# A change to a kernel

A Trainium2 kernel in raw Bass. Each change is traced through the code before it is run; then its result is given, and at the end why.

## The inputs

From the reference program:

~~~python
kernel_name = 'mk_seq_postln_d2_jaxref_r8_da7a6e'
~~~

The reference program's inputs, by name, type and shape:

~~~text
L0_attn_x: float32 [2, 2048, 128]
L0_attn_ln_g: float32 [128]
L0_attn_ln_b: float32 [128]
L0_attn_f_in_w: float32 [512, 128]
L0_attn_f_conv_w: float32 [256, 4]
L0_attn_f_conv_b: float32 [256]
L0_attn_f_xproj_w: float32 [96, 256]
L0_attn_f_dt_w: float32 [256, 64]
L0_attn_f_dt_b: float32 [256]
L0_attn_f_Alog: float32 [256, 16]
L0_attn_f_D: float32 [256]
L0_attn_f_out_w: float32 [128, 256]
L0_attn_b_in_w: float32 [512, 128]
L0_attn_b_conv_w: float32 [256, 4]
L0_attn_b_conv_b: float32 [256]
L0_attn_b_xproj_w: float32 [96, 256]
L0_attn_b_dt_w: float32 [256, 64]
L0_attn_b_dt_b: float32 [256]
L0_attn_b_Alog: float32 [256, 16]
L0_attn_b_D: float32 [256]
L0_attn_b_out_w: float32 [128, 256]
L0_ffn_router_w: float32 [128, 8]
L0_ffn_up_w: float32 [7, 128, 512]
L0_ffn_gate_w: float32 [7, 128, 512]
L0_ffn_down_w: float32 [7, 512, 128]
L0_ffn_shared_up_w: float32 [128, 512]
L0_ffn_shared_gate_w: float32 [128, 512]
L0_ffn_shared_down_w: float32 [512, 128]
L1_attn_w_qkv: float32 [128, 512]
L1_attn_b_qkv: float32 [512]
L1_attn_w_g: float32 [128, 256]
L1_attn_b_g: float32 [256]
L1_attn_w_p: float32 [256, 128]
L1_attn_b_p: float32 [128]
L1_ffn_Wr: float32 [8, 128]
L1_ffn_br: float32 [8]
L1_ffn_W1: float32 [8, 512, 128]
L1_ffn_b1: float32 [8, 512]
L1_ffn_W2: float32 [8, 128, 512]
L1_ffn_b2: float32 [8, 128]
~~~

## The kernel

This version passes the check below. Parts that the changes do not touch are left out, as marked.

~~~python
import concourse.bass as bass
from concourse import mybir
from contextlib import ExitStack
import numpy as np
F32, BF16, U32, I32 = mybir.dt.float32, mybir.dt.bfloat16, mybir.dt.uint32, mybir.dt.int32
ALU, ACT, AX = mybir.AluOpType, mybir.ActivationFunctionType, mybir.AxisListType
ds = bass.ds
P = 128
B, T, D = 2, 2048, 128
NT = B * T // P
TB = T // P
DI, NS, RK, TAPS = 256, 16, 64, 4
HALO = TAPS - 1
CH = 512
NCH = B * T // CH
# ... lines 16 to 25 left out
UNITS = 2 * NCH
STEPS = UNITS * NS
CG = 4
BY_G = (0, 1, 6, 11)
BY_V = (4, 5, 9, 10, 12, 13, 14, 15)
BY_P = tuple(n for n in range(NS) if n not in BY_G + BY_V)
PAIRS = tuple(BY_P[i:i + 2] for i in range(0, len(BY_P), 2))
# ... lines 33 to 63 left out
def build(nc, a, out):
    pe, v, act, g, sy = nc.tensor, nc.vector, nc.scalar, nc.gpsimd, nc.sync
    with ExitStack() as ctx:
# ... lines 67 to 74 left out
        def bank(scope, name, n=1):
# ... lines 76 to 95 left out
        bcrows = nc.dram_tensor("bcrows", (UNITS, 2 * NS, CH), F32, kind="Internal").ap()
# ... lines 97 to 153 left out
        def layer0_mamba():
# ... lines 155 to 160 left out
            s_din, s_ra = sem("dt_projected"), sem("relu_abs")
            s_slot, s_taken = sem("slot_filled"), sem("slot_taken")
            s_dtu = sem("dtu_made")
            s_b, s_db, s_gdb = sem("b_spread"), sem("inflow_by_vector"), sem("inflow_by_gpsimd")
# ... lines 165 to 173 left out
            with ExitStack() as k:
# ... lines 175 to 190 left out
                yt = sb(k, "yt", [P, HF * CH])
                hh = [sb(k, f"hh{i}", [P, HF, CH]) for i in range(HHS)]
                hc = [sb(k, f"hc{i}", [P, HF, CH]) for i in range(HCS)]
                cs = [sb(k, f"cs{i}", [P, CG, CH]) for i in range(2)]
                bs = [sb(k, f"bs{i}", [P, BG, CH]) for i in range(2)]
                da = [sb(k, f"da{i}", [P, CH]) for i in range(DAS)]
                dtut = sb(k, "dtut", [P, 4, DI])
                bt = [sb(k, f"bt{i}", [P, 4, NS]) for i in range(2)]
                dg = [sb(k, f"dg{i}", [P, 2, 4, HQ]) for i in range(DGS)]
                eye2 = sb(k, "eye2", [P, HQ])
                st = sb(k, "st", [P, 2, NS, HF])
                py = bank(k, "py", 2)
                pb = bank(k, "pb")
                pa2 = [bank(k, f"pa{i}", 2) for i in range(SLOTS // 2)]
                pa = [pa2[i // 2][:, i % 2 * CH:(i % 2 + 1) * CH] for i in range(SLOTS)]
                pq = bank(k, "pq")
                TURNS = (0, 12, 4, 8, 16, 20, 24, 28)
                conv = [(hc[i], yz[:, i, 0:DI]) for i in range(2)]
                def turn_rows(e):
                    return (hh[2], dt[1], dtu[1], rx)[e // 2][:, e % 2, :].rearrange("p (t d) -> p t d", d=D)
                def turn_bank(e):
                    return pb[:, :] if e in (0, 2) else py[:, 0:CH] if e % 2 else py[:, CH:2 * CH]
                def turned_to(e):
                    b, col = TURNS[e] // TB, HALO + TURNS[e] % TB * P
                    return xt[:, b, col:col + 4 * P]
                def tiles_of_turn(e):
                    return range(TURNS[e], TURNS[e] + 4)
                def pair_of(s):
                    return s // NS * len(PAIRS) + BY_P.index(s % NS) // 2
                def handed():
                    order = [("square", 0, f, h) for f in range(2) for h in range(HF)] + [("relu", 0, h) for h in range(HF)]
                    for s in range(STEPS):
                        m, n = s // NS, s % NS
                        if n in BY_P:
                            order += [("flow", pair_of(s), BY_P.index(n) % 2, j) for j in range(2)]
                        else:
                            order += [("step", s, h) for h in range(HF)]
                        if m >= 1 and n == LAG + 1:
                            order += [("y", m - 1, h) for h in range(HF)]
                        if m + 1 < UNITS and n in (10, 11):
                            order += [("square", m + 1, n - 10, h) for h in range(HF)]
                        if m + 1 < UNITS and n == 12:
                            order += [("relu", m + 1, h) for h in range(HF)]
                    return order + [("y", UNITS - 1, h) for h in range(HF)]
                handed_items = handed()
                turn = {item: i for i, item in enumerate(handed_items)}
                by_tensor = [item[0] == "y" for item in handed_items]
                def slot_count(i):
                    return i + 1 - sum(by_tensor[:i + 1])
                def dt_count(m):
                    return turn["relu", m, HF - 1] + 1
                def pre_count(k, j):
                    return (2 + 4 * (k - 1) if k else 0) + j + 1 - (2 if k == UNITS else 0)
                def tokens(m, t):
                    b, first = m // 2 // (NCH // B), m // 2 % (NCH // B) * CH
                    if m % 2 == 0:
                        return xt[:, b, first + t:first + t + CH]
                    top = T - 1 + 2 * HALO - first - t
                    return xt[:, b, top:top - CH:-1]
                def tiles_of_chunk(m):
                    b, j = m // 2 // (NCH // B), m // 2 % (NCH // B)
                    t = b * TB + 4 * (j if m % 2 == 0 else NCH // B - 1 - j)
                    return slice(t, t + 4)
                def is_second(m):
                    return m // 2 % (NCH // B) >= NCH // B // 2
                def followed(m):
                    return m // 2 % (NCH // B) < NCH // B - 1
                def kept_states(s):
                    return NS * sum(followed(m) for m in range(s // NS)) + (s % NS + 1 if followed(s // NS) else 0)
                def made(by, s):
                    return s // NS * len(by) + (by.index(s % NS) if s % NS in by else len(by)) + 1
                def free(i):
                    i -= SLOTS
                    return i // 2 * 2 + 2 if handed_items[i][0] == "flow" else i + 1
                def scanned(s):
                    k = s % NS
                    return (turn["flow", pair_of(s), HF - 1, BY_P.index(k) % 2] if k in BY_P else turn["step", s, HF - 1]) + 1
                def by_vector(s):
                    return s % NS in BY_V
                def by_pe(s):
# ... lines 271 to 277 stand in the diff
                    return t.rearrange("p (j k) -> p k j", k=4)
                def mamba_tensor():
                    def turn_x(e, s_rows, before):
                        for kt in range(4):
                            pe.wait_ge(s_rows, before + kt + 1)
                            i = pe.transpose(turn_bank(e)[:, kt * P:(kt + 1) * P], turn_rows(e)[:, kt, :], ident[:, :])
                        i.then_inc(s_xturn, 1)
                    def u_half(m, h, taps):
                        w = wd[m % 2]
                        bnk = pa[3] if m == 0 and h == 1 else pq
                        if taps[0] == 0:
                            if h == 0 and m >= 1:
                                pe.wait_ge(s_ra, 2 * m)
                                if m >= 3:
                                    pe.wait_ge(s_om, m - 2)
                            if h == 1 and m >= 1:
                                pe.wait_ge(s_pre, pre_count(m, 0 if m >= 2 else 2))
                        for t in taps:
                            i = pe.matmul(bnk[:, :], w[:, W_U + t * DI + h * P:W_U + t * DI + (h + 1) * P],
                                          tokens(m, t), start=t == 0, stop=t == TAPS - 1)
                        if taps[-1] == TAPS - 1:
                            i.then_inc(s_u, 1)
                    def z_half(m, h):
                        if h == 0 and m == UNITS - 1:
                            pe.wait_ge(s_om, m - 1)
                        elif m >= 1:
                            pe.wait_ge(s_pre, pre_count(m + 1, 1 + h))
                        pe.matmul((pq if m >= 1 else pa[2 + h])[:, :], wd[m % 2][:, W_Z + h * P:W_Z + (h + 1) * P],
                                  tokens(m, TAPS - 1), start=True, stop=True).then_inc(s_z, 1)
                    def x_project(m):
                        pe.wait_ge(s_uz, m + 1)
                        for h in range(HF):
                            i = pe.matmul(pq[:, :], wd[m % 2][:, W_X + h * P:W_X + (h + 1) * P], uz[m % 2][:, h, :],
                                          start=h == 0, stop=h == HF - 1)
                        i.then_inc(s_xp, 1)
                    def dt_project(m, h):
                        if h == 0:
                            pe.wait_ge(s_crow, m + 1)
                        elif m >= 1:
                            pe.wait_ge(s_ra, 2 * m + 1)
                        pe.matmul((pq if m >= 1 else py[:, h * CH:(h + 1) * CH])[:, :], wd[m % 2][P - RK:P, W_DT + h * P:W_DT + (h + 1) * P], crow[m % 2][P - RK:P, :],
                                  start=True, stop=True).then_inc(s_din, 1)
                    def out_project(m, of):
                        if of[0] == 0:
                            pe.wait_ge(s_taken, turn["y", m, HF - 1] + 1)
                            if m + 2 < UNITS:
                                pe.wait_ge(s_ra, 2 * (m + 3))
                            if m == UNITS - 2:
                                pe.wait_ge(s_pre, pre_count(UNITS, 3))
                                pe.wait_ge(s_shift, shift0 + 1)
                            pe.wait_ge(s_om, m)
                        for kt in of:
                            pe.matmul(pq[:, kt * P:(kt + 1) * P], (ident if is_second(m) else ident2)[:, :],
                                      bx[:, tiles_of_chunk(m).start + kt, :], start=True, stop=False)
                            for h in range(HF):
                                i = pe.matmul(pq[:, kt * P:(kt + 1) * P], yz[:, h, kt * P:(kt + 1) * P],
                                              wd[m % 2][:, W_O + h * D:W_O + (h + 1) * D], start=False, stop=h == HF - 1)
                        if of[-1] == 3:
                            i.then_inc(s_op, 1)
                    def prep(m, n):
# ... lines 338 to 345 stand in the diff
                            if n in (10, 11):
                                u_half(m + 1, 0, ((0, 1), (2, 3))[n - 10])
                            if n in (12, 13):
                                u_half(m + 1, 1, ((0, 1), (2, 3))[n - 12])
                        if m < UNITS and n in (14, 15):
                            z_half(m, n - 14)
                    def spread_b(s):
                        m, n = s // NS, s % NS
                        if made(BY_V, s) >= 2:
                            pe.wait_ge(s_db, made(BY_V, s) - 1)
                        pe.wait_ge(s_turnk, min(turned_count(m, 2) + (1 if n - 2 > BT_AT else 0), turned_count(UNITS - 1, 2)))
                        pe.matmul(pb[:, :], sel[:, n:n + 1].broadcast_to([P, P]), crow[m % 2][:, :], start=True, stop=True).then_inc(s_b, 1)
# ... lines 358 to 364 stand in the diff
                        i.then_inc(s_turned, 1)
                    def turn_dtu(m, h):
                        pe.wait_ge(s_dtu, m + 1)
                        if m >= 1:
                            pe.wait_ge(s_db, len(BY_V) * m)
                        pe.wait_ge(s_turnk, turned_count(m, h))
                        for kt in range(4):
                            i = pe.transpose(pb[:, kt * P:(kt + 1) * P], by_fours(dtu[m % 2][:, h, :])[:, kt, :], ident[:, :])
                        i.then_inc(s_turned, 1)
                    def inflow(s):
                        m, k, h = s // NS, pair_of(s), BY_P.index(s % NS) % 2
                        i = turn["flow", k, h, 0]
                        pe.wait_ge(s_turnk, turned_count(m, 1 + h))
                        pe.wait_ge(s_dg, k + 1)
                        if i >= SLOTS:
                            pe.wait_ge(s_taken, free(i + 1))
                        for kt in range(4):
                            for r in range(2):
                                rows = slice(r * HQ, (r + 1) * HQ)
                                mm = pe.matmul(pa[i % SLOTS + r].rearrange("p (j k n) -> p k n j", n=2, k=4)[:, kt, :, :],
                                               dtut[rows, kt, h * P:(h + 1) * P], dg[k % DGS][rows, :, kt, :], start=True, stop=True)
                        mm.then_inc(s_pin, 1)
                    def add_up(s):
                        n = s % NS
                        tiles = [(h, kt, slice(kt * P, (kt + 1) * P)) for h in range(HF) for kt in range(4)]
                        if n == 0:
                            if s >= NS:
                                pe.wait_ge(s_yt, s // NS)
                            else:
                                pe.wait_ge(s_xt, 6)
                        if n in DD_AT:
                            if s // NS < 2:
                                pe.wait_ge(s_wset, (HF + 2, 2 * HF + 3)[s // NS])
                            for h, kt, t in tiles:
                                if h == DD_AT.index(n):
                                    pe.matmul(py[:, h * CH + kt * P:h * CH + (kt + 1) * P], uz[s // NS % 2][:, h, t], dd[s // NS % 2][:, h, :],
                                              start=False, stop=False)
                        pe.wait_ge(s_hc, s + 1)
                        for h, kt, t in tiles:
                            i = pe.matmul(py[:, h * CH + kt * P:h * CH + (kt + 1) * P], hc[s % HCS][:, h, t], ident[:, :],
                                          is_transpose=True, start=n == 0 and kt == 0, stop=n == NS - 1 and kt == 3)
                        i.then_inc(s_ysum, 1)
                    def turn_back(m):
                        pe.wait_ge(s_yt, m + 1)
                        for h in range(HF):
                            i = turn["y", m, h]
                            pe.wait_ge(s_taken, free(i))
                            for kt in range(4):
                                mm = pe.transpose(pa[i % SLOTS][:, kt * P:(kt + 1) * P], yt[:, h * CH + kt * P:h * CH + (kt + 1) * P], ident[:, :])
                            mm.then_inc(s_yback, 1)
                    pe.wait_ge(s_const, 16)
                    turn_x(0, s_nv, 0)
                    pe.wait_ge(s_w[0], 48)
                    pe.wait_ge(s_wneg, 1)
                    pe.wait_ge(s_eps, 2)
                    pe.wait_ge(s_xt, 1)
                    u_half(0, 0, (0, 1, 2, 3))
                    u_half(0, 1, (0, 1, 2, 3))
                    turn_x(1, s_nv, 4)
                    x_project(0)
                    z_half(0, 0)
                    pe.wait_ge(s_xv, 1)
                    dt_project(0, 0)
                    dt_project(0, 1)
                    z_half(0, 1)
                    turn_x(2, s_nv, 8)
                    pe.wait_ge(s_crow, 1)
                    pe.wait_ge(s_w[1], 48)
                    pe.wait_ge(s_wneg, 3)
                    u_half(1, 0, (0, 1, 2, 3))
                    pe.wait_ge(s_xv, 2)
                    pe.wait_ge(s_small, 96)
                    turn_b(0)
                    pe.wait_ge(s_slot, slot_count(turn["relu", 0, HF - 1]))
                    turn_x(3, s_nv, 12)
                    turn_x(4, s_nv, 16)
                    u_half(1, 1, (0, 1, 2, 3))
                    for s in range(STEPS):
                        m, n = s // NS, s % NS
                        if n == 0:
                            turn_dtu(m, 0)
                        if s + 1 < STEPS and by_pe(s + 1):
                            inflow(s + 1)
                        if n == 1:
                            turn_dtu(m, 1)
                        if s + 2 < STEPS and by_vector(s + 2):
                            spread_b(s + 2)
                        if s in (1, 2, 3):
                            pe.wait_ge(s_xt, s + 1)
                            turn_x(4 + s, s_ng, 4 * s - 4)
                        if n == LAG + 1:
                            add_up(s - LAG - 1)
                            if m >= 1:
                                turn_back(m - 1)
                        if n != LAG and s >= LAG:
                            add_up(s - LAG)
                        if m + 1 < UNITS:
                            if n == BT_AT:
                                turn_b(m + 1)
                        prep(m + 1, n)
                    for s in range(STEPS - LAG, STEPS):
                        add_up(s)
                    turn_back(UNITS - 1)
                    out_project(UNITS - 1, (0, 1))
                    out_project(UNITS - 1, (2, 3))
                def mamba_scalar():
                    def keep_pre(k, j):
                        m = k if j < HF else k - 1
                        if j < HF:
                            act.wait_ge(s_u, 2 * k + j + 1)
                        else:
                            act.wait_ge(s_z, 2 * m + j - 1)
                        bias = wd[m % 2][:, W_CB + j:W_CB + j + 1] if j < HF else 0.0
                        bnk = pa[3] if (k, j) == (0, 1) else pq
                        act.activation(pre[:, j, :], bnk[:, :], ACT.Identity, bias=bias).then_inc(s_pre, 1)
                    def silu(k):
                        parts = slice(0 if k < UNITS else HF, 2 * HF if k else HF)
                        act.wait_ge(s_pre, pre_count(k, parts.stop - 1))
                        if k >= 2:
                            act.wait_ge(s_ysum, NS * (k - 2) + DD_AT[1] + 1)
                        act.activation(uz[k % 2][:, parts, :], pre[:, parts, :], ACT.Silu).then_inc(s_uz, 1)
                    def keep_rows(m):
                        act.wait_ge(s_xp, m + 1)
                        if m >= 2:
                            act.wait_ge(s_cout, 16 * (m - 1))
                            act.wait_ge(s_b, len(BY_V) * (m - 1))
                        act.activation(crow[m % 2][:, :], pq[:, :], ACT.Identity).then_inc(s_crow, 1)
                    def first_abs(h):
                        act.wait_ge(s_din, h + 1)
                        act.activation(ab[:, h, :], py[:, h * CH:(h + 1) * CH], ACT.Abs, bias=wd[0][:, W_DB + h:W_DB + h + 1]).then_inc(s_ra, 1)
                    def relu_abs(m, h):
                        bias = wd[m % 2][:, W_DB + h:W_DB + h + 1]
                        act.wait_ge(s_din, 2 * m + h + 1)
                        if m >= 1:
                            act.wait_ge(s_taken, dt_count(m - 1))
                        act.activation(rx[:, h, :], pq[:, :], ACT.Relu, bias=bias)
                        act.activation(ab[:, h, :], pq[:, :], ACT.Abs, bias=bias).then_inc(s_ra, 1)
                    def sigmoid(m):
                        act.wait_ge(s_ra, 2 * m + 2)
                        act.activation(ab[:, :, :], ab[:, :, :], ACT.Sigmoid, scale=-1.0,
                                       bias=keep[:, NCH + len(FACTORS):NCH + len(FACTORS) + 1]).then_inc(s_zz, 1)
                    def z_squared(m):
                        act.wait_ge(s_zz, 2 * m + 1)
                        act.activation(ww[:, :, :], ab[:, :, :], ACT.Square).then_inc(s_zz, 1)
                    def square(m, f):
                        act.wait_ge(s_zz, 2 * m + 2)
                        for h in range(HF):
                            i = turn["square", m, f, h]
                            if i >= SLOTS:
                                act.wait_ge(s_taken, free(i))
                            act.activation(pa[i % SLOTS][:, :], ww[:, h, :], ACT.Square, scale=SPREAD,
                                           bias=keep[:, NCH + f:NCH + f + 1]).then_inc(s_slot, 1)
                    def relu_again(m):
                        for h in range(HF):
                            i = turn["relu", m, h]
                            if i >= SLOTS:
                                act.wait_ge(s_taken, free(i))
                            if m == 0:
                                act.activation(pa[i % SLOTS][:, :], py[:, h * CH:(h + 1) * CH], ACT.Relu,
                                               bias=wd[0][:, W_DB + h:W_DB + h + 1]).then_inc(s_slot, 1)
                            else:
                                act.activation(pa[i % SLOTS][:, :], rx[:, h, :], ACT.Identity).then_inc(s_slot, 1)
                    def prep(m, n):
# ... lines 528 to 537 stand in the diff
                        if m < UNITS and n == 15:
                            keep_pre(m + 1, 2)
                        if m >= 2 and n == 0:
                            keep_pre(m, 3)
                        if n == 1:
                            silu(m)
                        if m >= 2 and n == 9:
                            collect(m - 2)
# ... lines 546 to 552 stand in the diff
                            if n == 11:
                                relu_again(m)
                    def collect(m):
                        act.wait_ge(s_op, m + 1)
                        act.activation(flat(bx[:, tiles_of_chunk(m), :]), pq[:, :], ACT.Identity).then_inc(s_om, 1)
                    def decays(s):
                        m, n = s // NS, s % NS
                        if n == 0:
                            act.wait_ge(s_taken, dt_count(m))
                            if m < 2:
                                act.wait_ge(s_wneg, 2 * m + 2)
                        if by_pe(s):
                            k, h = pair_of(s), BY_P.index(n) % 2
                            for j in range(2):
                                q = 4 * k + 2 * h + j
                                if q >= DAS:
                                    k0, j0 = (q - DAS) // 4, (q - DAS) % 4
                                    act.wait_ge(s_taken, turn["flow", k0, j0 // 2, j0 % 2] + 1)
                                a = W_A + h * NS + PAIRS[k % len(PAIRS)][j]
                                act.activation(da[q % DAS][:, :], dt[m % 2][:, h, :], ACT.Exp, scale=wd[m % 2][:, a:a + 1]).then_inc(s_slot, 1)
                        else:
                            for h in range(HF):
                                i = turn["step", s, h]
                                act.wait_ge(s_taken, free(i))
                                act.activation(pa[i % SLOTS][:, :], dt[m % 2][:, h, :], ACT.Exp,
                                               scale=wd[m % 2][:, W_A + h * NS + n:W_A + h * NS + n + 1]).then_inc(s_slot, 1)
                    def keep_b(m):
                        act.wait_ge(s_turned, turned_count(m, 0))
                        if m >= 2:
                            act.wait_ge(s_dg, len(PAIRS) * (m - 1))
                        act.activation(bt[m % 2][:, :, :], view(pb, 4, P)[:, :, 0:NS], ACT.Identity).then_inc(s_turnk, 1)
                    def keep_dtu(m, h):
                        act.wait_ge(s_turned, turned_count(m, 1 + h))
                        act.activation(dtut[:, :, h * P:(h + 1) * P], view(pb, 4, P), ACT.Identity).then_inc(s_turnk, 1)
                    def keep_sum(m):
                        act.wait_ge(s_ysum, NS * (m + 1))
                        if m >= 1:
                            act.wait_ge(s_yback, HF * m)
                        act.activation(yt[:, :], py[:, :], ACT.Identity).then_inc(s_yt, 1)
                    def keep_state(s):
                        if not followed(s // NS):
                            return
                        act.wait_ge(s_taken, scanned(s))
                        act.activation(st[:, s // NS % 2, s % NS, :], hh[s % HHS][:, :, CH - 1], ACT.Identity).then_inc(s_st, 1)
                    def roots(tiles, made):
                        act.wait_ge(s_mom, made)
                        t = slice(tiles.start, tiles.stop)
                        act.activation(rstd[:, t], moments[:, t, 1], ACT.Sqrt, bias=eps[:, 0:1]).then_inc(s_root, 1)
                        count["root"] += 1
                    def keep_turned(e):
                        act.wait_ge(s_xturn, e + 1)
                        act.activation(turned_to(e), turn_bank(e), ACT.Identity, bias=lnp[:, 1:2], scale=lnp[:, 0:1]).then_inc(s_xt, 1)
                    def decay_rates(i):
                        act.wait_ge(s_w[i], 48)
                        act.activation(wd[i][:, W_A:W_N], wd[i][:, W_A:W_N], ACT.Exp).then_inc(s_wset, 1)
                    def diagonals(i):
                        for h in range(HF):
                            act.activation(dd[i][:, h, :], ident[:, :], ACT.Identity, scale=wd[i][:, W_D + h:W_D + h + 1]).then_inc(s_wset, 1)
                    def first_silu(h):
                        act.wait_ge(s_pre, h + 1)
                        i = act.activation(uz[0][:, h, :], pre[:, h, :], ACT.Silu)
                        if h == HF - 1:
                            i.then_inc(s_uz, 1)
                    act.wait_ge(s_eps, 1)
                    act.activation(ab[:, 0, 0:1], eps[:, 0:1], ACT.Sqrt)
                    roots(range(0, 4), 1)
                    act.wait_ge(s_small, 96)
                    keep_turned(0)
                    decay_rates(0)
                    act.wait_ge(s_const, 16)
                    diagonals(0)
                    act.activation(ident2[:, :], ident[:, :], ACT.Identity, scale=2.0).then_inc(s_wset, 1)
                    roots(range(4, TB), 2)
                    keep_pre(0, 0)
                    first_silu(0)
                    keep_pre(0, 1)
                    first_silu(1)
                    roots(range(TB, NT), 3)
                    act.activation(ab[:, 0, 0:1], eps[:, 0:1], ACT.Sigmoid)
                    keep_rows(0)
                    first_abs(0)
                    first_abs(1)
                    sigmoid(0)
                    z_squared(0)
                    square(0, 0)
                    act.wait_ge(s_pre, 4)
                    square(0, 1)
                    relu_again(0)
                    keep_pre(1, 0)
# ... lines 642 to 651 stand in the diff
                            keep_pre(1, 1)
                        if s in (0, 2):
                            keep_turned(3 + s)
                            keep_turned(4 + s)
                        if s == 3:
                            keep_turned(7)
                        if s == 4:
                            decay_rates(1)
                            diagonals(1)
# ... lines 661 to 669 stand in the diff
                                act.wait_ge(s_mom, mom0 + 6)
                                roots_to(0, pq)
                            if n == 6:
                                act.activation(xn[:, :, D], number[:, :], ACT.Identity).then_inc(s_ns, 1)
                                count["ns"] += 1
                                act.wait_ge(s_shift, shift0 + 1)
                            if 6 <= n < 12:
                                first = 4 * ORDER[n - 6]
                                scalar_normed(xn, range(first, first + 4))
                    keep_state(STEPS - 2)
                    keep_state(STEPS - 1)
                    act.wait_ge(s_mom, mom0 + 7)
                    roots_to(1, pq)
                    act.wait_ge(s_shift, shift0 + 2)
                    scalar_normed(xn, range(NT - 4, NT))
                    keep_sum(UNITS - 1)
                    collect(UNITS - 1)
                def mamba_vector():
                    def factor(m, f):
                        for h in range(HF):
                            i = turn["square", m, f, h]
                            v.wait_ge(s_slot, slot_count(i))
                            if f > 0:
                                v.wait_ge(s_taken, turn["square", m, f - 1, h] + 1)
                            v.scalar_tensor_tensor(dt[m % 2][:, h, :], pa[i % SLOTS][:, :], FACTORS[f][1],
                                                   ab[:, h, :] if f == 0 else dt[m % 2][:, h, :], ALU.add, ALU.mult).then_inc(s_taken, 1)
                    def finish(m):
                        for h in range(HF):
                            i = turn["relu", m, h]
                            v.wait_ge(s_slot, slot_count(i))
                            v.wait_ge(s_taken, turn["square", m, 1, h] + 1)
                            v.tensor_tensor(dt[m % 2][:, h, :], pa[i % SLOTS][:, :], dt[m % 2][:, h, :], ALU.add).then_inc(s_taken, 1)
                    def prep(m, n):
                        if m < UNITS:
                            if n in (10, 11):
                                factor(m, n - 10)
                            if n == 12:
                                finish(m)
                    def inflow(s):
                        m = s // NS
                        if s % NS == BY_V[0]:
                            v.wait_ge(s_dtu, m + 1)
                        v.wait_ge(s_b, made(BY_V, s))
                        if s >= HHS:
                            v.wait_ge(s_hc, s - HHS + 1)
                            v.wait_ge(s_st, kept_states(s - HHS))
                        v.tensor_tensor(hh[s % HHS][:, :, :], dtu[m % 2][:, :, :],
                                        pb[:, :].unsqueeze(1).broadcast_to([P, HF, CH]), ALU.mult).then_inc(s_db, 1)
                    def scan(s):
                        m, n = s // NS, s % NS
                        first = m // 2 % (NCH // B) == 0
                        if n == 0 and not first:
                            v.wait_ge(s_st, kept_states(NS * (m - 1) - 1))
                        if by_pe(s):
                            k, h = pair_of(s), BY_P.index(n) % 2
                            own = PAIRS[k % len(PAIRS)]
                            if h == 0 and NS * m + own[1] >= HHS:
                                v.wait_ge(s_hc, NS * m + own[1] - HHS + 1)
                                v.wait_ge(s_st, kept_states(NS * m + own[1] - HHS))
                            v.wait_ge(s_pin, 2 * k + h + 1)
                            for j, nj in enumerate(own):
                                i, q = turn["flow", k, h, j], 4 * k + 2 * h + j
                                v.wait_ge(s_slot, slot_count(i))
                                inflows = pa2[i // 2 % (SLOTS // 2)][:, j::2]
                                v.tensor_tensor_scan(hh[(NS * m + nj) % HHS][:, h, :], da[q % DAS][:, :], inflows,
                                                     0.0 if first else st[:, m % 2, nj, h:h + 1], ALU.mult, ALU.add).then_inc(s_taken, 1)
                        else:
                            if by_vector(s):
                                v.wait_ge(s_db, made(BY_V, s))
                            else:
                                v.wait_ge(s_gdb, made(BY_G, s))
                            for h in range(HF):
                                i = turn["step", s, h]
                                v.wait_ge(s_slot, slot_count(i))
                                v.tensor_tensor_scan(hh[s % HHS][:, h, :], pa[i % SLOTS][:, :], hh[s % HHS][:, h, :],
                                                     0.0 if first else st[:, m % 2, n, h:h + 1], ALU.mult, ALU.add).then_inc(s_taken, 1)
                    def gate(m):
                        if m >= 1:
                            v.wait_ge(s_op, m)
                        v.wait_ge(s_uz, m + 2)
# ... lines 750 to 820 left out
                    for s in range(STEPS):
                        m, n = s // NS, s % NS
                        if s + 1 < STEPS and by_vector(s + 1):
# ... lines 824 to 835 left out
                        if m == UNITS - 1:
# ... lines 837 to 839 left out
                    gate(UNITS - 1)
                def mamba_gpsimd():
                    def dt_times_u(m):
                        g.wait_ge(s_taken, dt_count(m))
                        g.wait_ge(s_uz, m + 1)
                        if m >= 2:
                            g.wait_ge(s_db, len(BY_V) * (m - 1))
# ... lines 847 to 849 left out
                    def inflow(s):
                        m, i = s // NS, BY_G.index(s % NS)
# ... lines 852 to 888 left out
                    for s in range(STEPS):
                        m, n = s // NS, s % NS
                        if s + 3 < STEPS and (s + 3) % NS in BY_G and s + 3 > 1:
                            inflow(s + 3)
                        for k in range(1, UNITS * len(PAIRS)):
# ... lines 894 to 896 left out
                        if n == 12 and m + 1 < UNITS:
                            dt_times_u(m + 1)
                def mamba_sync():
# ... lines 900 to 936 left out
                    for m in range(UNITS):
# ... lines 938 to 943 left out
                        if m + 1 < UNITS:
# ... lines 945 to 947 left out
                        if m + 1 < UNITS:
# ... lines 949 to 974 left out
        def layer0_experts(xn, ysort, factor2, load_more, load_last, more_vector):
            with ExitStack() as k:
# ... lines 977 to 982 left out
                before = sb(k, "before", [P, P], BF16)
# ... lines 984 to 1010 left out
                def weights_sync():
                    sy.dma_start(before[:, :], a["before"]).then_inc(s_rt, 16)
# ... lines 1013 to 1128 left out
                def place_tensor():
                    pe.wait_ge(s_rt, 48)
                    pe.wait_ge(s_hot, 1)
                    pe.matmul(pl[:, 0:NT * NE], before[:, :], flat(hot_b[:, :, :]), start=True, stop=True)
# ... lines 1133 to 1407 left out
        def layer1(rot, held, s_tab, s_rot, s_centre, xn, ysort0, factor2):
# ... lines 1409 to 1432 left out
            with ExitStack() as k:
# ... lines 1434 to 1468 left out
                before, every = sb(k, "before", [P, P], BF16), sb(k, "every", [P, P], BF16)
# ... lines 1470 to 1496 left out
                def ahead(c):
# ... lines 1498 to 1500 left out
                def spreads(c):
                    return sum((1 <= t <= TB) + (ahead(t) is not None) + (behind(t) is not None) for t in range(c + 1))
# ... lines 1503 to 1506 left out
                def routing_sync():
# ... lines 1508 to 1510 left out
                    sy.dma_start(before[:, :], a["before"]).then_inc(s_rt, 16)
# ... lines 1512 to 1578 left out
                def ranks_tensor(place, bnk):
                    pe.wait_ge(s_hot, place + 2)
                    pe.matmul(bnk[:, 0:GT * NE], before[:, :], flat(hot_b[:, :, :]), start=True, stop=True)
# ... lines 1582 to 1648 left out
                def turn_xs(j):
                    if j in HALVES:
                        h = HALVES.index(j)
# ... lines 1652 to 2048 left out
                def retention_vector():
# ... lines 2050 to 2092 left out
                    def inverse(c):
                        if c >= 1:
                            v.wait_ge(s_lr, c)
                        for chunk, s_made, at in ((ahead(c), s_imo, 0), (behind(c), s_omo, B)):
# ... lines 2097 to 2109 left out
                    def in_shift(c):
# ... lines 2111 to 2113 left out
                        v.scalar_tensor_tensor(ish[c % 2][:, :], means[:, :, ahead(c)], -1.0, lr[:, c, 0:B], ALU.mult, ALU.mult).then_inc(s_ish, 1)
# ... lines 2115 to 2370 left out
def constants():
# ... lines 2372 to 2380 left out
    k["before"] = np.triu(np.ones((P, P), np.float32), 1).astype(mybir.dt.np(BF16))
# ... lines 2382 to 2393 left out
    decays = lambda n: np.exp(log[:, None] * n)
    norm = 1.0 / np.sqrt(np.cumsum(decays(np.arange(T)), axis=1)) * DK ** -0.5
# ... lines 2396 to 2398 left out
    k["edge"] = np.stack([by_head(decays(np.arange(P) + 1)), by_head(decays(P - 1 - np.arange(P)))], 1).astype(f32)
# ... lines 2400 to 2406 left out
    k["gam"] = by_head(decays(np.array([P]))).astype(f32)
# ... lines 2408 to 2454 left out
~~~

## The check

Each version is built for the chip and then run in the instruction-level simulator with its race detector on. The run must end, and the outputs must be finite and agree with the reference within bounds. A version can fail by a data race, a semaphore race, a deadlock, NaN or inf, wrong values, a read of memory that it has not written, or a refusal by the build. The simulator fills memory that was never written with NaN and refuses most reads of bytes that still belong to an earlier tile. The race detector takes semaphore waits and drains, with what follows from them, as order. Queue order serves between TensorE's matmuls and transposes, except in the row-tile case below; on another engine it does not order a compute instruction's write after an earlier compute instruction's read, whatever the distance. It also counts as data races, when nothing orders them, two engines on one PSUM bank and 32-partition quadrant, reads included; two matmuls from different row tiles of one tiling mode into one bank and quadrant; and two Pool instructions in which different Q7 cores both read or both write the same 16 partitions, the cores being counted from each operand's start partition. A wait on an engine's compute instruction covers its earlier compute instructions. Most reads of SBUF or PSUM bytes last written under another tensor's name are refused, padding included.

## Change 1, to the kernel above

~~~diff
--- before.py
+++ after.py
@@ -271,7 +271,7 @@
                     return s % NS in BY_P
                 def before(by, s):
                     return s // NS * len(by) + sum(n < s % NS for n in by)
-                BT_AT, DD_AT = 6, (11, 12)
+                BT_AT, DD_AT = 5, (11, 12)
                 def turned_count(m, part):
                     return 3 * m + part + 1
                 def by_fours(t):
@@ -338,8 +338,8 @@
                         if m < UNITS:
                             if n == 3:
                                 x_project(m)
-                            if n in (6, 7):
-                                dt_project(m, n - 6)
+                            if n in (5, 6):
+                                dt_project(m, n - 5)
                         if m >= 2 and m - 2 < UNITS - 1 and n in (8, 9):
                             out_project(m - 2, ((0, 1), (2, 3))[n - 8])
                         if m + 1 < UNITS:
@@ -358,7 +358,7 @@
                     def turn_b(m):
                         pe.wait_ge(s_crow, m + 1)
                         if m >= 1:
-                            pe.wait_ge(s_db, before(BY_V, NS * (m - 1) + BT_AT))
+                            pe.wait_ge(s_db, before(BY_V, NS * (m - 1) + BT_AT + 1))
                             pe.wait_ge(s_turnk, turned_count(m - 1, 2))
                         for kt in range(4):
                             i = pe.transpose(pb[:, kt * P:(kt + 1) * P], by_fours(crow[m % 2][:, :])[:, kt, :], ident[:, :])
@@ -528,10 +528,9 @@
                         if m < UNITS:
                             if n == 4:
                                 keep_rows(m)
+                            if n in (6, 7):
+                                relu_abs(m, n - 6)
                             if n == 7:
-                                relu_abs(m, 0)
-                            if n == 8:
-                                relu_abs(m, 1)
                                 sigmoid(m)
                         if m + 1 < UNITS and n == 14:
                             keep_pre(m + 1, 1)
@@ -546,7 +545,7 @@
                         if m + 1 < UNITS and n == 11:
                             keep_pre(m + 1, 0)
                         if m < UNITS:
-                            if n == 9:
+                            if n == 8:
                                 z_squared(m)
                             if n in (9, 10):
                                 square(m, n - 9)
@@ -642,10 +641,15 @@
                     keep_b(0)
                     decays(0)
                     for s in range(STEPS):
-                        if s + 1 < STEPS:
+                        ahead = s + 1 < STEPS and by_pe(s + 1) and BY_P.index((s + 1) % NS) % 2
+                        if s + 1 < STEPS and not ahead:
                             decays(s + 1)
+                        if s % NS == BT_AT + 1 and s // NS + 1 < UNITS:
+                            keep_b(s // NS + 1)
                         if s % NS < HF:
                             keep_dtu(s // NS, s % NS)
+                        if s + 2 < STEPS and by_pe(s + 2) and BY_P.index((s + 2) % NS) % 2:
+                            decays(s + 2)
                         if s >= 2:
                             keep_state(s - 2)
                         if s == 1:
@@ -661,9 +665,6 @@
                         if s % NS == LAG and s >= NS:
                             keep_sum(s // NS - 1)
                         prep(s // NS + 1, s % NS)
-                        if s // NS + 1 < UNITS:
-                            if s % NS == BT_AT + 1:
-                                keep_b(s // NS + 1)
                         if s // NS == UNITS - 1:
                             n = s % NS
                             if n == 1:
~~~

### Trace

1. The hunks, in order.
- `BT_AT` goes from 6 to 5. It places `turn_b`/`keep_b` (bank `pb`, buffers `bt`, semaphores `s_turned`, `s_turnk`) and feeds the test in `spread_b`.
- PE `prep`: `dt_project` (bank `pq`, `s_din`) moves from n = 6, 7 to 5, 6.
- `turn_b`: the `s_db` bound is taken at `BT_AT + 1`.
- ACT `prep`: `relu_abs` (`rx`, `ab`, `pq`, `s_ra`) moves from n = 7, 8 to 6, 7; `sigmoid` moves from 8 to 7.
- `z_squared` (`ww`, `s_zz`) moves from 9 to 8.
- ACT loop: `decays` of each second pair step (`da`, `s_slot`) is issued earlier; `keep_b` moves to before `keep_dtu` and `keep_state`.
- The old `keep_b` place at the end of the loop body is removed.

2. Constants. BY_G = (0,1,6,11), BY_V = (4,5,9,10,12..15), so BY_P = (2,3,7,8) and PAIRS = ((2,3),(7,8)). PSUM holds `py` 2, `pb` 1, `pq` 1 and `pa`; `pa[3]` is used, and eight banks leave at most four, so SLOTS = 4.

3. `pb` users. `spread_b(s + 2)` runs on PE at n = 2, 3, 7, 8, 10, 11, 12, 13, and `turn_dtu` at 0, 1. `turn_b(m + 1)` now stands at n = 5, after the spread for step 5 and before the one for step 9. Is the vector engine done with the step 5 spread? The bound for unit m+1 is `before(BY_V, 16m + 6)` = 8m + 2, which counts steps 4 and 5. Without the `+ 1` it would be 8m + 1 and one short. The new bound equals the old one, and it closes.

4. `pb` after `turn_b`. `spread_b` at step 9 has n - 2 = 7 > 5, so it waits for 3m + 4, which is `keep_b(m + 1)`. Steps 4 and 5 give 2 and 3, no addition, 3m + 3. The set of steps that add one is unchanged. In the last unit the `min` caps the value at `turned_count(UNITS - 1, 2)`, as no further `keep_b` comes. ACT increments `s_turnk` as keep_b(0)=1, keep_dtu(0,0)=2, keep_dtu(0,1)=3, keep_b(1)=4, the same order as before.

5. Could `keep_b(m + 1)` on ACT at n = 6 wait on PE while PE waits on later ACT work? It needs PE's `turn_b` at n = 5. That needs vector `inflow` of step 5, which the vector loop issues at iteration 4. This inflow waits for `kept_states(5 - HHS)`; `hh[2]` exists, so HHS is at least 3, and the state kept is at most step 2, which ACT keeps at its n = 4. `turn_b` also needs `s_crow`, from `keep_rows` at ACT n = 4, which needs `x_project` at PE n = 3. All are before ACT n = 6. If LAG were 4, PE n = 5 would also hold `turn_back`, whose slots need scan 4 and `keep_sum` at ACT n = 4, still earlier. No cycle there.

6. `bt[m % 2]` at the earlier time: `keep_b(m)` waits `s_dg` for 2(m - 1), all pairs of unit m - 2, whose readers are thus done. It runs in unit m - 1, after those pairs were consumed. Closed by that wait.

7. `pq`. PE order is x_project 3, dt 5, dt 6, out_project 8 and 9, u 10 to 13, z 14 and 15. dt(m,0) waits `s_crow >= m + 1`, so `keep_rows` has read the bank. dt(m,1) waits `s_ra >= 2m + 1`, given by the second read of `relu_abs(m,0)`. out_project(m-2) waits `2 * (m + 1)`, which is `relu_abs(m,1)`. For m = 1 the values are 3 and 4, after the two counts of `first_abs`. The bank never has two engines at once.

8. Rendezvous at n = 6: PE's dt(m,1) waits for ACT's `relu_abs(m,0)`, which sits after `decays(7)`, `keep_b`, `decays(8)` and `keep_state(4)`. `keep_state(4)` needs scan 4, whose inflow and slot come from PE n = 2 and ACT n = 3. PE's `inflow(7)` stands before dt(m,1), so the scan of 7 is not held back by that wait. ACT n = 7 then needs dt(m,1) from PE n = 6, which needs only ACT n = 6. This runs forward.

9. `rx`, `ab`, `ww`. Does `relu_abs(m,0)` overwrite `rx` or `ab` too early? It waits `dt_count(m - 1)`: the vector engine took the relu slots, which ACT filled from `rx`, and the factors on `ab` precede that. The startup rows in `rx` (e = 6, 7) are transposed at PE s = 2, 3, and `keep_turned(7)` at ACT s = 3 waits `s_xturn >= 8`, before s = 6. `sigmoid` waits 2m + 2, `z_squared` waits the first `s_zz`, and `square` at n = 9 waits the second. Earlier reads of `ww` are also covered by `dt_count(m - 1)`. Nothing is lost.

10. The ACT loop. At n = 1: decays(2), keep_dtu(m,1), decays(3); at n = 2 `ahead` is true and nothing is issued. At n = 6: decays(7), keep_b, decays(8); at n = 7 skipped; at n = 8 decays(9). Each step is issued exactly once: no odd pair step is below 3, and at the last s, where s + 1 = STEPS, both guards are false. The order of `s_slot` increments stays 2, 3, 4 and 7, 8, 9, and the squares come at 9 and 10 after decays(10) and decays(11), so `slot_count` still matches `handed`.

11. `da` reuse. The early decays(3) and decays(8) have q = 4k + 2, 4k + 3 and wait for the scan that used q - DAS. With DAS = 4 these are scans of the previous pair: for decays(8) the scan of step 3, which needs ACT decays(3) at n = 1, PE `inflow(3)` at n = 2 and kept states at most step 0. All precede ACT n = 6. The write follows the read through `s_taken`. A larger DAS only loosens this.

12. What if DAS is 2 or 3? Then decays(8) would wait for scan 7 with h = 0, which waits `kept_states(16m + 8 - HHS)`. With HHS = 3 that is step 5, kept at ACT n = 7 after the old decays(8) too, so the passing version would have locked. Only HHS = 4 with DAS below 4 would newly lock, since `keep_state(4)` now follows decays(8). The lines that set DAS and HHS are left out, so this stays a residue, not a finding.

13. Remaining places. The local name `ahead` is a variable of `mamba_scalar`; the functions `ahead` belong to layer 1. `dt[m % 2]` is complete before decays(3), since decays(0) waited `dt_count(m)`. `crow` is overwritten by `keep_rows` only behind `s_b`, a PE count later than the `turn_b` and `dt_project` reads of that buffer. In the last unit `prep(UNITS, n)` runs no dt or relu, so `roots_to(0, pq)` meets the same bank state as before.

14. Weighing. No printed line gives a conflict or a certain lock. The riskiest new access is `turn_b` writing `pb` at n = 5, closed by `before(BY_V, NS * (m - 1) + BT_AT + 1)`. The next is the early `da` write, closed by its `s_taken` wait; the leftover risk is a lock if `da` has fewer than four buffers. The forecast is a pass.

Verdict before the run: it passes the check (chance of passing: 86 in 100).

### Result

The version passed the check. It also gave the right result on a Trainium2 chip.

## Why change 1 passed

A near version failed with a data race:

~~~text
PsumBankConflict: PSUM bank conflict (core 0): PE WRITE(pb) and the earlier DVE READ(pb) both use PSUM bank 2, partitions 0-31, and nothing orders them: the earlier instruction is DVE instruction #114 and engine PE is only synchronized with DVE instructions through #113.
Prior Instruction I-7559 : DVE TensorTensor wait:S[b_spread]>=2 out=[dt.float32@hh5_set:[[1024, 128], [1, 1024]]] in=[dt.float32@dtu0_set:[[1024, 128], [1, 1024]], dt.float32@pb_set:[[512, 128], [0, 2], [1, 512]]] op=AluOpType.mult  update:S[inflow_by_vector]++1
[cut]
~~~

From that version to this one:

~~~diff
--- before.py
+++ after.py
@@ -359,5 +359,5 @@
                         pe.wait_ge(s_crow, m + 1)
                         if m >= 1:
-                            pe.wait_ge(s_db, before(BY_V, NS * (m - 1) + BT_AT))
+                            pe.wait_ge(s_db, before(BY_V, NS * (m - 1) + BT_AT + 1))
                             pe.wait_ge(s_turnk, turned_count(m - 1, 2))
                         for kt in range(4):
~~~

The weak point is bank `pb` when `turn_b(m + 1)` moves from n = 6 to n = 5. By then PE has spread B for steps 4 and 5 into that bank, and the vector engine must have multiplied both.

The line that holds is `pe.wait_ge(s_db, before(BY_V, NS * (m - 1) + BT_AT + 1))`. For unit 1 it gives `before(BY_V, 6)` = 2, steps 4 and 5. The kernel before the change got the same 2 from `BT_AT` = 6 without the `+ 1`.

In the near version `BT_AT` = 5 without the `+ 1` gives `before(BY_V, 5)` = 1. Its message names a DVE TensorTensor that waits `S[b_spread]>=2`, reads `pb`, writes `hh5` and updates `inflow_by_vector`: the product for step 5. PE is ordered with DVE only "through #113", one short of that #114. The PE write is likely the first transpose of `turn_b(1)`; the message names only `pb`. The spread of step 5 does not help, since it waits only for `made(BY_V, s) - 1` = 1.

The rule is the check's and the message's: two engines on one bank and quadrant need order. The Trainium skill's PSUM page calls this a hardware error.

The trace in hindsight. The forecast was right. Step 3 decided it: it gave 8m + 2 with the `+ 1` and "one short" without, which is exactly the near version's race.

Step 12 left open a new lock with HHS = 4 and DAS below 4. The near message prints `hh5`, so if HHS is unchanged between the versions it is at least 6. `kept_states(16m + 8 - HHS)` then reaches at most step 2, kept at ACT n = 4, so that lock is excluded whatever DAS is; the pass agrees.

Step 5's place for the vector inflow, step 6's readers of `bt` and step 12's sizes rested on left-out lines.

To carry over. When a constant that places a PSUM write in a loop moves to an earlier iteration, recount every wait derived from it against the reads issued up to the new place, including one that the unchanged strict comparison now leaves out.
